# A change to a kernel

A Trainium2 kernel in raw Bass. Each change is traced through the code before it is run; then its result is given, and at the end why.

## The reference

~~~python
import numpy as np
import jax
import jax.numpy as jnp
def _softmax(x, axis=-1):
    return jax.nn.softmax(x, axis=axis)
def _gelu(x):
    return jax.nn.gelu(x, approximate=True)
def _silu(x):
    return jax.nn.silu(x)
def _sigmoid(x):
    return jax.nn.sigmoid(x)
def _layernorm(x, axis=-1, eps=1e-5):
    m = jnp.mean(x, axis=axis, keepdims=True)
    v = jnp.var(x, axis=axis, keepdims=True)
    return (x - m) / jnp.sqrt(v + eps)
def _scatter_add(tgt, idx, src, axis=0):
    return tgt.at[idx].add(src)
def _segment_sum(src, seg, n):
    return jax.ops.segment_sum(src, seg, n)
kernel_name = 'mk_adj_preln_d1_adj_128_438da9'
def setup_inputs(seed: int = 0):
    np.random.seed(seed)
    _w = jnp.asarray
    def _rec_inputs():
        import jax
        import jax.numpy as jnp
        _gk = jax.random.key(seed)
        x = 0.0002279 + 0.9999 * jax.random.normal(jax.random.fold_in(_gk, 1), (8192, 128), jnp.float32)
        _a = jax.random.bernoulli(jax.random.fold_in(_gk, 2), 0.000488281, (8192, 8192))
        adj = _a.astype(jnp.int32)
        return x, adj
    x, adj = _rec_inputs()
    def _L0_gnn_setup():
        import jax, jax.numpy as jnp
        import numpy as np
        N, D = (8192, 128)
        key = jax.random.key(seed)
        k1, k2, k3 = jax.random.split(key, 3)
        adj = jax.random.randint(k1, (N, N), 0, 2, dtype=jnp.int32)
        emb = jax.random.normal(k2, (N, D), dtype=jnp.float32)
        attn = jax.random.normal(k3, (2 * D, 1), dtype=jnp.float32)
        return {'adj': adj, 'emb': emb, 'attn': attn}
    _L0_gnn_all = _L0_gnn_setup()
    _L0_gnn_in = {k: v for k, v in _L0_gnn_all.items() if k in ('attn', )}
    del _L0_gnn_all
    return {
        "x": x,
        "adj": adj,
        "L0_gnn_attn": _L0_gnn_in["attn"],
    }
def reference(x, adj, L0_gnn_attn):
    import jax
    import jax.numpy as jnp
    def _L0_gnn_ref(adj, emb, attn):
        import jax, jax.numpy as jnp
        import numpy as np
        N, D = (8192, 128)
        d = emb.shape[1]
        s_i = emb @ attn[:d]
        s_j = emb @ attn[d:]
        e = jax.nn.leaky_relu(s_i + s_j.T, negative_slope=0.2)
        neg_inf = jnp.float32(-1000000000.0)
        e = e + jnp.where(adj > 0, jnp.float32(0.0), neg_inf)
        alpha = jax.nn.softmax(e, axis=1)
        return alpha @ emb
    h = jnp.maximum(_layernorm(x, axis=-1), 0.0)
    x = x + _L0_gnn_ref(adj, h, L0_gnn_attn)
    return x
_drawn_inputs = setup_inputs
def setup_inputs(seed=0):
    import zlib
    import numpy as np
    out = dict(_drawn_inputs(seed))
    spreads = {}
    factors = {}
    for name, (base, spread) in spreads.items():
        noise = np.random.default_rng([zlib.crc32(name.encode()), seed]).standard_normal(out[name].shape)
        drawn = base * np.exp(spread * noise) if base else spread * noise
        out[name] = jnp.asarray(drawn.astype(out[name].dtype))
    for name, factor in factors.items():
        out[name] = (out[name] * factor).astype(out[name].dtype)
    return out
~~~

## The kernel

This version passes the check below. Parts that the changes do not touch are left out, as marked.

~~~python
import concourse.bass as bass
from concourse import mybir
from contextlib import ExitStack
def graph_attention_kernel(nc: bass.Bass, x: bass.AP, adj: bass.AP, attn: bass.AP, out: bass.AP):
    fp32, bf16, i32, fp8 = mybir.dt.float32, mybir.dt.bfloat16, mybir.dt.int32, mybir.dt.float8e3
    ALU = mybir.AluOpType
    ACT = mybir.ActivationFunctionType
    AX = mybir.AxisListType
    ds = bass.ds
    P = 128
    N, D = x.shape
    TILES = N // P
    PAIRS = TILES // 2
    HALF = N // 2
    CHUNKS = 8
    WORDS = N // CHUNKS
    BANK = 512
    BANKS = WORDS // BANK
    QUARTERS = 4
    PART = WORDS // QUARTERS
    CAND = 8 * QUARTERS
    CODES = CAND * CHUNKS
    DIGITS = CHUNKS // 2
    HALVES = 5
    SHIFTS = [3 * (c // 2) + 2 * (c % 2) for c in range(CHUNKS)]
    EACH = sum(8 ** d for d in range(DIGITS)) * WORDS
    UNIT = 11.0
    LOW = -34
    MANTISSA = 23
    INDEX = 10
    EXPONENT = 255 << MANTISSA
    FIRST = 127 + INDEX
    EMPTY = WORDS - 0.5
    SKIP = float(2 ** 20)
    COLS = D + 4
    ONE, SJ, SI, ROW = D, D + 1, D + 2, D + 3
    REC = CAND + 2
    SLOTS = 12
    OWN = 4
# ... lines 40 to 42 left out
    CLOSING = 3
    BODY = PAIRS - CLOSING
# ... lines 45 to 54 left out
    IDS = 4
# ... lines 56 to 77 left out
    with ctx:
# ... lines 79 to 82 left out
        def sem(name):
            return ctx.enter_context(nc.semaphore(name))
        adj_ring = sb("adj_ring", [P, HALVES, HALF], i32)
        sign_ring = sb("sign_ring", [P, 4, HALF], fp8)
        h_all = sb("h_all", [P, TILES, COLS], fp32)
# ... lines 88 to 102 left out
        before = sb("before", [P, P], bf16)
# ... lines 104 to 107 left out
        code_mask = sb("code_mask", [P, CHUNKS], i32)
        fill = sb("fill", [P, SLOTS], fp32)
        floor = sb("floor", [P, 4, OWN], fp32)
# ... lines 111 to 117 left out
        cand = sb("cand", [P, 2, 2, REC], fp32)
        cand_i = sb("cand_i", [P, 2, CAND], i32)
        codes = terms[:, :, :].rearrange("p k d -> p (k d)")[:, 0:2 * CODES].bitcast(i32) \
            .rearrange("p (a w c) -> p a w c", a=2, c=CHUNKS)
        best = sb("best", [P, 4, OWN], fp32)
        unused = sb("unused", [P, SLOTS], fp32)
        chunk = sb("chunk", [P, SLOTS], i32)
        power = sb("power", [P, SLOTS], i32)
        offset = sb("offset", [P, SLOTS], fp32)
        near_id = sb("near_id", [P, IDS, SLOTS], i32)
        invalid = sb("invalid", [P, IDS, 4 * OWN], fp32)
        degree = sb("degree", [P, TILES, 2], fp32)
        fullest = sb("fullest", [P, 2], fp32)
        missing = sb("missing", [P, 2], fp32)
# ... lines 132 to 156 left out
        row_m = sb("row_m", [P, 2], i32)
# ... lines 158 to 166 left out
        severe = sb("severe", [P, TILES], bf16)
# ... lines 168 to 170 left out
        stats = hot_flat[:, 0:6 * TILES].rearrange("p (t k) -> p t k", k=6)
        over, crowded, in_list, spilled, severe_1, severe_no = (
            hot_flat[:, i * TILES:(i + 1) * TILES] for i in range(6))
        above = hot_flat[:, 6 * TILES:7 * TILES]
        far_rows = hot_flat[:, 7 * TILES:8 * TILES].bitcast(i32)
        codes_flat = codes[:, :, :, :].rearrange("p a w c -> p (a w c)").bitcast(fp32)
        mean, var, gap, rstd, shift = (codes_flat[:, i * TILES:(i + 1) * TILES] for i in range(5))
        codes_m = codes[:, 0, :, :]
# ... lines 179 to 185 left out
        far_tiles, far_parts = end(1, i32), end(1, i32)
        far_id, far_si, far_sj = end(1, i32), end(1, fp32), end(DB, fp32)
        far_run, far_old, far_part, far_new = end(1, fp32), end(1, fp32), end(1, fp32), end(1, fp32)
        far_neg, far_scale, far_inv = end(1, fp32), end(1, fp32), end(1, fp32)
        far_out, far_acc = end(D, fp32), end(ONE + 1, fp32)
# ... lines 191 to 198 left out
        lost = early(TILES, fp32)
# ... lines 200 to 210 left out
        lone_id = [home(1, i32) for home in homes]
        lone_x, lone_out = ([home(D, fp32) for home in homes] for _ in range(2))
        lone_acc = early(ONE + 1, fp32)
        far_x = end(D, fp32)
        lone_size = [TILES // n * e for n, e in zip(LONE_PARTS, LONE_CAP)]
# ... lines 216 to 218 left out
        assert early_taken[0] <= DEAD * D
        far_h = end(DB * COLS, fp32).rearrange("p (k c) -> p k c", k=DB)
        assert taken[0] <= HALF
        weight_d = end(CLOSING * 4 * OWN, fp32).rearrange("p (g k) -> p g k", g=CLOSING)
# ... lines 223 to 231 left out
        products = near[:, :, :, :].rearrange("p e k c -> p (e k c)")
        words = [pb(f"words{i}", [P, WORDS], fp32) for i in range(3)]
        rank = pb("rank", [P, BANK], fp32)
        listing = pb("listing", [P, BANK], fp32)
# ... lines 236 to 242 stand in the diff
        lone_rec = [rank[0:LONE_CAP[0], 76:77], words[1][0:LONE_CAP[1], BANK + 16:BANK + 17]]
        lone_spread = [rank[:, 448:448 + LONE_CAP[0]], words[0][:, BANK:BANK + LONE_CAP[1]]]
        lone_sum = [rank[0:LONE_CAP[0], 260:260 + ONE + 1], words[2][0:LONE_CAP[1], BANK:BANK + ONE + 1]]
        x_in = [sem(f"x_in{i}") for i in range(XC)]
# ... lines 247 to 265 left out
        extreme_spread = sem("extreme_spread")
        bounds_ready = sem("bounds_ready")
        table_out = sem("table_out")
        signed = sem("signed")
        packed = sem("packed")
# ... lines 271 to 276 stand in the diff
        keyed = sem("keyed")
        hot_ready = sem("hot_ready")
        listed = sem("listed")
        near_in = [sem(f"near_in{i}") for i in range(RING)]
        scoring = sem("scoring")
# ... lines 282 to 285 left out
        diagonal_ready = sem("diagonal_ready")
# ... lines 287 to 330 left out
        far_stored = sem("far_stored")
        far_free = sem("far_free")
        dve_passed = sem("dve_passed")
        pool_passed = sem("pool_passed")
        sp_passed = sem("sp_passed")
# ... lines 336 to 341 stand in the diff
        FIND_M = 13
        SCORE_M = 4
        MIX_M = 19
        SIZING = 11
        LONE_MARK = 6
# ... lines 347 to 349 left out
        MIXES = {p: [p - 2] for p in range(2, PAIRS)}
        block = ctx.enter_context(nc.Block())
        @block.sync
        def _(sp):
            for c in range(XC):
                sp.dma_start(x_all[:, c * XT:(c + 1) * XT, :], x_t[:, c * XT:(c + 1) * XT, :]).then_inc(x_in[c], 16)
                if c == 0:
                    sp.dma_start(attn_b[:, :], attn.rearrange("d o -> o d").broadcast_to([P, 2 * D])) \
                        .then_inc(attn_in, 16)
            def load_pair(p):
                for n in range(4 * p, 4 * p + 4):
                    if n >= HALVES:
                        sp.wait_ge(signed, n - HALVES + 1)
# ... lines 363 to 371 left out
            for p in range(2, PAIRS):
# ... lines 373 to 375 left out
            for g in range(PAIRS - 4, BODY + 1):
                store_pair(g)
            sp.wait_ge(sizes_ready, 2)
            tiles = sp.value_load(far_tiles[0:1, 0:1], min_val=1, max_val=TILES)
# ... lines 380 to 392 left out
        def _(pool):
# ... lines 394 to 399 left out
            nc.gpsimd.memset(place_w[:, :], UNIT).then_inc(consts, 1)
            pool.wait_ge(consts, 1)
            nc.gpsimd.memset(place_w[32:64, :], UNIT / 32)
            nc.gpsimd.iota(place[0:32, :], pattern=[[1, WORDS // 32], [0, 32]], base=0, channel_multiplier=0,
                           allow_small_or_imprecise_dtypes=True)
            nc.gpsimd.iota(place[32:64, :], pattern=[[0, WORDS // 32], [1, 32]], base=0, channel_multiplier=0,
                           allow_small_or_imprecise_dtypes=True).then_inc(consts, 1)
            pool.wait_ge(consts, 2)
            for d in range(DIGITS):
                nc.gpsimd.affine_select(out=pack_w[:, d, :], in_=pack_w[:, d, :], compare_op=ALU.not_equal,
                                        fill=2.0 ** -LOW * 8 ** d * WORDS, base=0, pattern=[[-1, P]],
                                        channel_multiplier=1)
            nc.gpsimd.affine_select(out=ident[:, :], in_=ident[:, :], compare_op=ALU.not_equal, fill=1.0,
                                    base=0, pattern=[[-1, P]], channel_multiplier=1)
            nc.gpsimd.affine_select(out=before[:, :], in_=ones[:, :], compare_op=ALU.is_gt, fill=0.0,
                                    base=0, pattern=[[1, P]], channel_multiplier=-1).then_inc(consts, 1)
            nc.gpsimd.memset(near[:, :, :, :], 0.0).then_inc(near_zeroed, 1)
            for c in range(CHUNKS):
                nc.gpsimd.memset(code_mask[:, c:c + 1], 2 ** SHIFTS[c] * WORDS + WORDS - 1)
            nc.gpsimd.memset(fill[:, :], SKIP)
            nc.gpsimd.memset(floor[:, :, :], EMPTY)
# ... lines 421 to 423 left out
            nc.gpsimd.iota(tile_no[:, :], pattern=[[1, TILES]], base=1, channel_multiplier=0,
                           allow_small_or_imprecise_dtypes=True)
            nc.gpsimd.iota(row_far[:, :], pattern=[[1, TILES]], base=int(FAR), channel_multiplier=TILES,
                           allow_small_or_imprecise_dtypes=True)
            nc.gpsimd.iota(h_all[:, :, ROW], pattern=[[1, TILES]], base=1, channel_multiplier=TILES,
# ... lines 429 to 432 left out
            nc.gpsimd.memset(fill[:, 0:1], float(WORDS // 2))
            nc.gpsimd.memset(fill[:, 2 * OWN:2 * OWN + 1], float(WORDS // 2))
            nc.gpsimd.memset(floor[:, 0, 0:1], -1.0)
            nc.gpsimd.memset(floor[:, 2, 0:1], -1.0)
            nc.gpsimd.memset(fresh[:, 0:1], NOTHING).then_inc(consts, 1)
            last = slice((XC - 1) * XT, TILES)
            pool.wait_ge(scaled, 2 * XC)
            for t in range((XC - 1) * XT, TILES):
                nc.gpsimd.tensor_scalar(h_all[:, t, 0:D], x_all[:, t, :], rstd[:, t:t + 1], shift[:, t:t + 1],
                                        ALU.mult, ALU.add).then_inc(pool_scaled, 1)
            pool.wait_ge(pool_scaled, XT)
            nc.gpsimd.tensor_scalar(h_all[:, last, 0:D], h_all[:, last, 0:D], 0.0, None, ALU.max).then_inc(h_last, 1)
            for c in range(XC):
                pool.wait_ge(scores_ready, 2 * c + 2)
                pool.dma_start(table_t[:, c * XT:(c + 1) * XT, :], h_all[:, c * XT:(c + 1) * XT, :]) \
                    .then_inc(table_out, 16)
            pool.wait_ge(h_mean_ready, 2)
            pool.dma_start(table[0:1, :], mean_row).then_inc(table_out, 16)
            pool.wait_ge(table_out, 16 * (XC + 1))
# ... lines 452 to 462 stand in the diff
                        bounds_check=last_code, oob_is_err=False).then_inc(near_in[p % RING], 16)
            def gather_m(m, slots):
                if slots[0] == 0:
                    pool.wait_ge(id_m_ready, m + 1)
                    if m > 0:
                        pool.wait_ge(mixed_m_ready, m)
                for k in slots:
# ... lines 470 to 473 left out
                if slots[-1] == DEEP - 1:
# ... lines 475 to 492 left out
            def store_lone(b):
                pool.wait_ge(lone_out_ready[b], 1)
                for e in range(2):
                    pool.wait_ge(stored[e], 16 * (((EARLY, PAIRS)[b] + 1 - e) // 2))
                pool.indirect_dma_start(
                    out=out, out_offset=bass.IndirectOffsetOnAxis(ap=lone_id[b][:, 0:1], axis=0),
                    in_=lone_out[b], in_offset=None,
                    bounds_check=last_row, oob_is_err=False).then_inc(lone_stored[b], 16)
# ... lines 501 to 507 stand in the diff
                if m >= 0 and p % SEG < len(DEEP_PARTS):
                    at = sum(DEEP_PARTS[:p % SEG])
                    gather_m(m, range(at, at + DEEP_PARTS[p % SEG]))
            gather_m(SEGS - 1, range(0, DEEP))
# ... lines 512 to 514 left out
            tiles = pool.value_load(far_tiles[0:1, 0:1], min_val=1, max_val=TILES)
            parts = pool.value_load(far_parts[0:1, 0:1], min_val=1, max_val=DC)
            for e in range(2):
                pool.wait_ge(stored[e], 16 * PAIRS // 2)
# ... lines 519 to 534 left out
        def _(act):
            act.wait_ge(consts, 1)
            def sign_tile(t, halves=(0, 1)):
                for h in halves:
# ... lines 539 to 543 left out
                    nc.scalar.activation(bytes_of, adj_ring[:, n % HALVES, :].rearrange("p (d r i) -> p d r i", r=2, i=WORDS),
                                         ACT.Sign, bias=half_neg[:, :], saturate=False,
                                         accum_out=degree[:, t, h:h + 1]).then_inc(signed, 1)
            def root_quarter(c):
                cs = slice(c * XT, (c + 1) * XT)
                act.wait_ge(setup, 5 * c + 5)
                nc.scalar.activation(rstd[:, cs], var[:, cs], ACT.Sqrt, bias=eps[:, :]).then_inc(std_ready, 1)
            def relu_quarter(c):
                act.wait_ge(scaled, 2 * c + 2)
                for t in range(c * XT, (c + 1) * XT):
                    nc.scalar.activation(h_all[:, t, 0:D], x_all[:, t, :], ACT.Relu,
# ... lines 555 to 562 left out
            def write_diagonals(g):
                i = g - BODY
# ... lines 565 to 567 left out
                for k in range(4 * OWN):
                    nc.scalar.activation(diagonal[:, i % 2, k, :], ident[:, :], ACT.Copy,
                                         scale=weight_d[:, i, k:k + 1]).then_inc(diagonal_ready, 1)
            def close_pair(g):
                act.wait_ge(closing_ready, g - BODY + 1)
                nc.scalar.activation(x_all[:, 2 * g:2 * g + 2, :].rearrange("p a d -> p (a d)"), closing[g - BODY], ACT.Copy) \
# ... lines 574 to 592 left out
            def exp_step(p):
                for g in MIXES.get(p, []):
                    exp_pair(g)
                for c in early_parts(p - 1 - FIRST_STEP):
                    exp_lone(0, c)
            for p in range(1, PAIRS):
                sign_tile(2 * p, (0,))
                exp_step(p - 1)
                sign_tile(2 * p, (1,))
# ... lines 602 to 609 stand in the diff
            close_pair(BODY)
            write_diagonals(BODY + 1)
            exp_lone(LAST, 0)
            close_pair(BODY + 1)
            store_pair(BODY + 1)
            exp_pair(BODY + 2)
            exp_lone(LAST, 1)
            write_diagonals(BODY + 2)
            close_pair(BODY + 2)
            store_pair(BODY + 2)
            act.wait_ge(sizes_ready, 2)
            tiles = act.value_load(far_tiles[0:1, 0:1], min_val=1, max_val=TILES)
# ... lines 622 to 634 left out
        def _(dve):
            nc.vector.memset(h_all[:, :, ONE:ONE + 1], 1.0).then_inc(ones_ready, 1)
            def stats_quarter(c):
                cs = slice(c * XT, (c + 1) * XT)
# ... lines 639 to 644 left out
                nc.vector.tensor_tensor(gap[:, cs], stats[:, cs, 1], stats[:, cs, 4], ALU.subtract).then_inc(setup, 1)
# ... lines 646 to 650 left out
                nc.vector.scalar_tensor_tensor(var[:, cs], var[:, cs], 1.0 / D, gap[:, cs], ALU.mult, ALU.add) \
                    .then_inc(setup, 1)
            def scale_quarter(c):
                cs = slice(c * XT, (c + 1) * XT)
# ... lines 655 to 659 left out
            def score_quarter(c, a):
# ... lines 661 to 669 left out
                prods = products[:, a * XT * D:(a + 1) * XT * D].rearrange("p (t d) -> p t d", d=D)
                nc.vector.tensor_tensor(
                    prods, h_all[:, c * XT:(c + 1) * XT, 0:D],
                    attn_b[:, a * D:(a + 1) * D].unsqueeze(1).broadcast_to([P, XT, D]), ALU.mult) \
                    .then_inc(products_ready, 1)
                dve.wait_ge(products_ready, 2 * c + a + 1)
                nc.vector.tensor_reduce(h_all[:, c * XT:(c + 1) * XT, (SI, SJ)[a]], prods, AX.X, ALU.add) \
                    .then_inc(scores_ready, 1)
            def max_tile(t):
# ... lines 679 to 682 left out
                for q in range(QUARTERS):
                    last = nc.vector.max(out=cand[:, p % 2, t % 2, 8 * q:8 * q + 8],
                                         in_=words[t % 3][:, q * PART:(q + 1) * PART])
                last.then_inc(maxed, 1)
            best_f = best[:, :, :].rearrange("p g k -> p (g k)")
            floor_f = floor[:, :, :].rearrange("p g k -> p (g k)")
            def find_pair(p):
                f = FIND * p
                e = p % 2
                dve.wait_ge(maxed, 2 * p + 2)
                nc.vector.tensor_scalar(cand_i[:, :, :], cand[:, e, :, 0:CAND], 1.0 / UNIT, 3.0 * EACH,
                                        ALU.mult, ALU.add).then_inc(find, 1)
                nc.vector.tensor_copy(cand[:, e, :, CAND:REC], h_all[:, 2 * p:2 * p + 2, SI:ROW + 1]).then_inc(find, 1)
                dve.wait_ge(find, f + 1)
                nc.vector.tensor_scalar(cand_i[:, :, :], cand_i[:, :, :], EACH, None, ALU.bitwise_xor).then_inc(find, 1)
                dve.wait_ge(find, f + 3)
                nc.vector.tensor_tensor(
                    codes[:, :, :, :].rearrange("p a w c -> p (a w) c"),
                    cand_i[:, :, :].rearrange("p a w -> p (a w)").unsqueeze(2).broadcast_to([P, 2 * CAND, CHUNKS]),
                    code_mask[:, :].unsqueeze(1).broadcast_to([P, 2 * CAND, CHUNKS]), ALU.bitwise_and) \
                    .then_inc(find, 1)
                nc.vector.tensor_copy(cand[:, e, :, 0:CAND], cand_i[:, :, :]).then_inc(find, 1)
                dve.wait_ge(find, f + 4)
                nc.vector.max(out=best_f[:, 0:8], in_=codes[:, 0, :, :].rearrange("p w c -> p (w c)"))
                nc.vector.max(out=best_f[:, 8:16], in_=codes[:, 1, :, :].rearrange("p w c -> p (w c)")) \
                    .then_inc(find, 1)
                dve.wait_ge(find, f + 5)
                least = cand[:, e, :, 0:CAND].rearrange("p a (q k) -> p a q k", k=8)[:, :, :, 7]
                nc.vector.tensor_reduce(fullest[:, :], least, AX.X, ALU.max).then_inc(find, 1)
                dve.wait_ge(find, f + 6)
                nc.vector.tensor_scalar(floor[:, 3::-2, ::-1], best[:, 1::2, :], EMPTY, None, ALU.max).then_inc(find, 1)
                dve.wait_ge(find, f + 8)
                nc.vector.tensor_tensor(invalid[:, p % IDS, :], best_f[:, :], floor_f[:, :], ALU.is_lt) \
                    .then_inc(find, 1)
                dve.wait_ge(find, f + 9)
                nc.vector.tensor_tensor(best[:, 1, :], best[:, 1, :], best[:, 3, ::-1], ALU.max).then_inc(find, 1)
                dve.wait_ge(find, f + 10)
                nc.vector.tensor_scalar(power[:, :], best_f[:, 0:SLOTS].bitcast(i32), EXPONENT, None,
                                        ALU.bitwise_and).then_inc(find, 1)
                nc.vector.scalar_tensor_tensor(unused[:, :], best_f[:, 0:SLOTS], EMPTY, fill[:, :],
                                               ALU.is_lt, ALU.mult).then_inc(find, 1)
                dve.wait_ge(find, f + 11)
                nc.vector.tensor_scalar(chunk[:, :], power[:, :], 2.0 / 3 / 2 ** MANTISSA, -2.0 / 3 * FIRST,
                                        ALU.mult, ALU.add).then_inc(find, 1)
                dve.wait_ge(find, f + 12)
                nc.vector.scalar_tensor_tensor(unused[:, :], unused[:, :], 1.0, best_f[:, 0:SLOTS],
                                               ALU.add, ALU.add).then_inc(find, 1)
                dve.wait_ge(find, f + 13)
                nc.vector.scalar_tensor_tensor(offset[:, :], chunk[:, :], float(WORDS), power[:, :].bitcast(fp32),
                                               ALU.mult, ALU.subtract).then_inc(find, 1)
                dve.wait_ge(find, f + 15)
                nc.vector.tensor_tensor(near_id[:, p % IDS, :], offset[:, :], unused[:, :], ALU.add) \
# ... lines 735 to 744 stand in the diff
                nc.vector.scalar_tensor_tensor(lacking[:, :], missing[:, :], 2.0, degree[:, ts, 0],
                                               ALU.mult, ALU.add).then_inc(flagging, 1)
                dve.wait_ge(flagging, f + 1)
                nc.vector.scalar_tensor_tensor(excess[:, ts], lacking[:, :], float(N - 16), degree[:, ts, 1],
                                               ALU.add, ALU.add).then_inc(flagging, 1)
# ... lines 750 to 753 left out
                nc.vector.scalar_tensor_tensor(listable[:, ts], fullest[:, :], EMPTY, curve[:, :],
                                               ALU.is_lt, ALU.mult).then_inc(flagging, 1)
# ... lines 756 to 758 left out
                nc.vector.tensor_scalar(flag[:, p % 2, :], listable[:, ts], 0.0, None, ALU.is_lt) \
# ... lines 760 to 768 left out
            def key_pair(p):
                ts = slice(2 * p, 2 * p + 2)
# ... lines 771 to 777 left out
            def mark_severe():
                dve.wait_ge(keyed, PAIRS)
                nc.vector.tensor_scalar(over[:, :], excess[:, :], 0.0, None, ALU.is_gt).then_inc(sizing, 1)
                nc.vector.tensor_scalar(in_list[:, :], key[:, :], 0.0, None, ALU.is_lt).then_inc(sizing, 1)
# ... lines 782 to 795 left out
            def size_loop():
                dve.wait_ge(severe_counted, 1)
                nc.vector.scalar_tensor_tensor(severe_no[:, :], rank[:, 0:TILES], 0.0, tile_no[:, :], ALU.is_gt, ALU.mult) \
                    .then_inc(sizing, 1)
                dve.wait_ge(sizing, 8)
                nc.vector.tensor_reduce(last_no[:, :], severe_no[:, :], AX.X, ALU.max).then_inc(sizing, 1)
                dve.wait_ge(sizing, 9)
                nc.vector.tensor_scalar(some[:, :], last_no[:, :], 1.0, float(DC - 1), ALU.min, ALU.mult) \
# ... lines 804 to 808 left out
            def score_pair(g):
                s = SCORE * g
                e = g % RING
                own = 2 * OWN
                dve.wait_ge(near_in[e], 16 * SLOTS * (g // RING) + 16 * SLOTS)
                nc.vector.tensor_scalar(score[:, 0:own], near[:, e, 0:own, SJ], h_all[:, 2 * g, SI:SI + 1], None,
                                        ALU.add).then_inc(scoring, 1)
                nc.vector.tensor_scalar(score[:, own:own + OWN], near[:, e, own:SLOTS, SJ],
                                        h_all[:, 2 * g + 1, SI:SI + 1], None, ALU.add).then_inc(scoring, 1)
                nc.vector.tensor_scalar(score[:, own + OWN:2 * own], near[:, e, own - 1:OWN - 1:-1, SJ],
                                        h_all[:, 2 * g + 1, SI:SI + 1], None, ALU.add).then_inc(scoring, 1)
                dve.wait_ge(scoring, s + 3)
                nc.vector.scalar_tensor_tensor(valid_score[:, :], invalid[:, g % IDS, :], NOTHING, score[:, :],
                                               ALU.mult, ALU.add).then_inc(scoring, 1)
                dve.wait_ge(scoring, s + 4)
                nc.vector.scalar_tensor_tensor(leaky[:, :], valid_score[:, :], 0.2, valid_score[:, :],
                                               ALU.mult, ALU.max).then_inc(scoring, 1)
                dve.wait_ge(scoring, s + 5)
                leaky_k = leaky[:, :].rearrange("p (a k) -> p a k", a=2)
                nc.vector.tensor_reduce(top[:, :], leaky_k, AX.X, ALU.max).then_inc(scoring, 1)
                dve.wait_ge(scoring, s + 6)
                nc.vector.tensor_tensor(below[:, g % 2, :].rearrange("p (a k) -> p a k", a=2), leaky_k,
                                        top[:, :].unsqueeze(2).broadcast_to([P, 2, own]), ALU.subtract) \
                    .then_inc(below_ready, 1)
            def weigh_mix(g):
# ... lines 834 to 836 left out
                nc.vector.tensor_reduce(total[:, :], weight_k, AX.X, ALU.add).then_inc(mixing, 1)
                dve.wait_ge(mixing, m + 1)
                nc.vector.reciprocal(inv[:, :], total[:, :]).then_inc(mixing, 1)
            def add_row(g, a):
                m = MIX * g + 2 + 3 * a
                e = g % RING
                own = 2 * OWN
                if a == 0:
# ... lines 845 to 848 left out
                    runs = [(slice(0, own), slice(0, own), slice(0, own))]
                else:
                    dve.wait_ge(mixing, m - 1)
                    runs = [(slice(own, SLOTS), slice(own, own + OWN), slice(0, OWN)),
                            (slice(own - 1, OWN - 1, -1), slice(own + OWN, 2 * own), slice(OWN, own))]
                for slots, weights, at in runs:
                    nc.vector.tensor_tensor(
                        terms[:, at, :], near[:, e, slots, 0:D],
                        weight[:, g % 2, weights].unsqueeze(2).broadcast_to([P, at.stop - at.start, D]), ALU.mult) \
                        .then_inc(mixing, 1)
                dve.wait_ge(mixing, m + len(runs))
                nc.vector.tensor_reduce(sums[:, a, :], terms[:, :, :].rearrange("p k d -> p d k"),
                                        AX.X, ALU.add).then_inc(mixing, 1)
                dve.wait_ge(mixing, m + len(runs) + 1)
                ins = nc.vector.scalar_tensor_tensor(x_all[:, 2 * g + a, :], sums[:, a, :], inv[:, a:a + 1],
                                                     x_all[:, 2 * g + a, :], ALU.mult, ALU.add)
# ... lines 865 to 870 stand in the diff
                dve.wait_ge(mixing, m + 1)
                nc.vector.reciprocal(inv[:, :], total[:, :]).then_inc(mixing, 1)
                dve.wait_ge(mixing, m + 2)
                nc.vector.tensor_tensor(weight_d[:, g - BODY, :].rearrange("p (a k) -> p a k", a=2), weight_k,
                                        inv[:, :].unsqueeze(2).broadcast_to([P, 2, 2 * OWN]), ALU.mult) \
                    .then_inc(weight_d_ready, 1)
            def find_deep(m):
# ... lines 878 to 881 left out
                nc.vector.tensor_copy(cand_m[:, :], listing[:, 0:CAND]).then_inc(find_m, 1)
                nc.vector.tensor_copy(si_m[:, :], listing[:, CAND:CAND + 1]).then_inc(find_m, 1)
                nc.vector.tensor_scalar(no_row_m[:, :], listing[:, CAND + 1:REC], 0.5, FAR, ALU.is_lt, ALU.mult) \
                    .then_inc(find_m, 1)
                dve.wait_ge(find_m, f + 3)
                nc.vector.scalar_tensor_tensor(row_m[:, m % 2:m % 2 + 1], listing[:, CAND + 1:REC], -1.0, no_row_m[:, :],
                                               ALU.add, ALU.add).then_inc(find_m, 1)
                nc.vector.tensor_tensor(
                    codes_m[:, :, :], cand_m[:, :].unsqueeze(2).broadcast_to([P, CAND, CHUNKS]),
                    code_mask[:, :].unsqueeze(1).broadcast_to([P, CAND, CHUNKS]), ALU.bitwise_and) \
# ... lines 892 to 901 left out
                nc.vector.tensor_scalar(unused_m[:, :], best_m[:, :], EMPTY, SKIP, ALU.is_lt, ALU.mult) \
                    .then_inc(find_m, 1)
                nc.vector.tensor_scalar(power_m[:, :], best_m[:, :].bitcast(i32), EXPONENT, None,
                                        ALU.bitwise_and).then_inc(find_m, 1)
# ... lines 906 to 908 left out
                nc.vector.tensor_scalar(chunk_m[:, :], power_m[:, :], 2.0 / 3 / 2 ** MANTISSA, -2.0 / 3 * FIRST,
                                        ALU.mult, ALU.add).then_inc(find_m, 1)
                dve.wait_ge(find_m, f + 12)
                nc.vector.scalar_tensor_tensor(offset_m[:, :], chunk_m[:, :], float(WORDS),
                                               power_m[:, :].bitcast(fp32), ALU.mult, ALU.subtract).then_inc(find_m, 1)
                dve.wait_ge(find_m, f + 13)
                nc.vector.tensor_tensor(id_m[:, :], offset_m[:, :], absent_m[:, :], ALU.add).then_inc(id_m_ready, 1)
            def score_deep(m):
# ... lines 917 to 927 left out
                nc.vector.tensor_reduce(top_m[:, :], leaky_m[:, :], AX.X, ALU.max).then_inc(scoring_m, 1)
                dve.wait_ge(scoring_m, s + 4)
                nc.vector.tensor_scalar(below_m[:, :], leaky_m[:, :], top_m[:, 0:1], None, ALU.subtract) \
                    .then_inc(below_m_ready, 1)
            def add_deep(m):
# ... lines 933 to 941 left out
                for k in range(DEEP):
                    acc = mixed_m[:, k % 2, :]
                    if k < 2:
                        ins = nc.vector.tensor_scalar(acc, near_m[:, k, 0:D], weight_nm[:, k:k + 1], None, ALU.mult)
# ... lines 946 to 956 left out
            def lone_mark(b):
# ... lines 958 to 969 left out
                nc.vector.tensor_tensor(lone_at[b], lonely[b], h_all[:, ts, ROW], ALU.mult).then_inc(lone[b], 1)
# ... lines 971 to 974 left out
            def lone_compact(b):
# ... lines 976 to 981 left out
                nc.vector.tensor_tensor(equal, h_all[:, ts, ROW].unsqueeze(1).broadcast_to(form),
                                        top.unsqueeze(2).broadcast_to(form), ALU.is_equal).then_inc(lone[b], 1)
# ... lines 984 to 987 left out
                nc.vector.tensor_reduce(lone_si[b], picks, AX.X, ALU.add).then_inc(lone[b], 1)
# ... lines 989 to 996 left out
                nc.vector.tensor_reduce(lone_few[b], lone_total[:, 0:LONE], AX.X, ALU.add).then_inc(lone[b], 1)
# ... lines 998 to 1027 left out
            def lone_part(b, c):
# ... lines 1029 to 1043 left out
                nc.vector.scalar_tensor_tensor(tiled, tiled, MASKED, lone_max[b].unsqueeze(1).broadcast_to(form),
                                               ALU.add, ALU.subtract).then_inc(lone_masked[b], 1)
# ... lines 1046 to 1054 left out
            def lone_end(b):
# ... lines 1056 to 1065 left out
                nc.vector.scalar_tensor_tensor(lone_out[b][0:e, :], total[:, 0:D], lone_inv[b][0:e, 0:1],
# ... lines 1067 to 1094 left out
            nc.vector.tensor_reduce(extreme[:, 0:1], h_all[:, :, SJ], AX.X, ALU.max).then_inc(extreme_ready, 1)
            nc.vector.tensor_reduce(extreme[:, 1:2], h_all[:, :, SJ], AX.X, ALU.min, negate=True) \
                .then_inc(extreme_ready, 1)
            dve.wait_ge(h_summed, 1)
            nc.vector.memset(mean_row[:, D:COLS], 0.0).then_inc(h_mean_ready, 1)
            nc.vector.tensor_scalar(mean_row[:, 0:D], listing[0:1, 0:D], 1.0 / N, None, ALU.mult) \
# ... lines 1101 to 1104 left out
            nc.vector.tensor_reduce(extreme_t[:, :], rank[0:2, 0:P], AX.X, ALU.max).then_inc(extreme_t_ready, 1)
            max_tile(1)
            find_pair(0)
# ... lines 1108 to 1114 left out
            nc.vector.tensor_scalar(above[:, :], h_all[:, :, SI], most[:, 0:1], None, ALU.is_gt) \
                .then_inc(bounds_ready, 1)
            dve.wait_ge(bounds_ready, 4)
            nc.vector.scalar_tensor_tensor(wild[:, :], h_all[:, :, SI], least_si[:, 0:1], above[:, :],
                                           ALU.is_lt, ALU.max).then_inc(bounds_ready, 1)
            flag_pair(0)
            for p in range(1, PAIRS):
# ... lines 1122 to 1155 stand in the diff
                    size_loop()
                    dve.sem_inc(far_used, 1)
                    break
                lone_step(p)
                for g in mixes:
                    add_row(g, 1)
                lone_close(p)
            score_pair(BODY + 2)
            lone_part(LAST, 1)
            weigh_pair(BODY + 2)
            dve.wait_ge(sizes_ready, 2)
            tiles = dve.value_load(far_tiles[0:1, 0:1], min_val=1, max_val=TILES)
            parts = dve.value_load(far_parts[0:1, 0:1], min_val=1, max_val=DC)
            dve.wait_ge(sizing, SIZING)
            with dve.Fori(0, tiles) as t:
                with dve.Fori(0, parts) as c:
# ... lines 1172 to 1180 left out
                    nc.vector.tensor_scalar(far_si[:, :], h_all[:, ds(t, 1), SI], 0.0, None, ALU.add) \
# ... lines 1182 to 1201 left out
                    nc.vector.tensor_reduce(far_part[:, :], far_masked, AX.X, ALU.max).then_inc(far_step, 1)
# ... lines 1203 to 1217 left out
                    nc.vector.scalar_tensor_tensor(far_out, far_acc[:, 0:D], far_inv[:, 0:1], far_x,
# ... lines 1219 to 1223 left out
        def _(pe):
            pe.wait_ge(consts, 3)
            def sum_quarter(c):
# ... lines 1227 to 1230 left out
                for t in range(c * XT, (c + 1) * XT):
                    last = nc.tensor.matmul(listing[0:1, 0:D], h_all[:, t, ONE:ONE + 1], h_all[:, t, 0:D],
                                            start=(t == 0), stop=(t == TILES - 1))
                if c == XC - 1:
                    last.then_inc(h_summed, 1)
            def pack_tile(t):
                at = words[t % 3]
                if t >= 3:
                    pe.wait_ge(maxed, t - 2)
# ... lines 1240 to 1242 left out
                for d in range(DIGITS):
# ... lines 1244 to 1246 left out
                    if d % (DIGITS // 2) == 0:
                        pe.wait_ge(signed, n + 1)
# ... lines 1249 to 1276 left out
            def mix_pair(g, rows=(0, 1)):
                i = g - BODY
                own = 2 * OWN
                pe.wait_ge(near_in[g % RING], 16 * SLOTS * (g // RING) + 16 * SLOTS)
                for a in rows:
                    at = closing[i][:, a * D:(a + 1) * D]
                    nc.tensor.matmul(at, ident[:, :], x_all[:, 2 * g + a, :], start=True, stop=False)
                    for k in range(own):
                        slot = k if a == 0 else own + k if k < OWN else SLOTS - 1 - k
                        pe.wait_ge(diagonal_ready, 4 * OWN * i + a * own + k + 1)
                        last = nc.tensor.matmul(at, diagonal[:, i % 2, a * own + k, :], near[:, g % RING, slot, 0:D],
                                                start=False, stop=(k == own - 1))
                if rows[-1] == 1:
                    last.then_inc(closing_ready, 1)
# ... lines 1291 to 1298 left out
            def lone_spreads(b):
                pe.wait_ge(lone_hot_ready[b], LONE)
                pe.wait_ge(lone[b], LONE_MARK + (LONE_HOT, 4)[b])
                for k in range(LONE):
                    nc.tensor.matmul(lone_spread[b], lone_si[b][:, k:k + 1].broadcast_to([P, P]), lone_hot[b][:, k, :],
# ... lines 1304 to 1308 left out
            def lone_matmuls(b, c):
                e = LONE_CAP[b]
                lt = TILES // LONE_PARTS[b]
# ... lines 1312 to 1319 left out
                for k in range(lt):
                    last = nc.tensor.matmul(lone_sum[b], part[:, k * e:(k + 1) * e], h_all[:, c * lt + k, 0:ONE + 1],
# ... lines 1322 to 1334 left out
            nc.tensor.matmul(rank[:, 128:130], extreme_t[:, 0:1].broadcast_to([2, P]), ident[0:2, 0:2],
# ... lines 1336 to 1341 left out
            for p in range(2, PAIRS):
# ... lines 1343 to 1345 left out
                if p == PAIRS - 1:
                    rank_pair(p - 1)
                pack_tile(2 * p + 1)
                if p < PAIRS - 1:
# ... lines 1350 to 1352 left out
                if p >= FIRST_STEP - 1:
                    pe.wait_ge(keyed, p)
                if p == FIRST_STEP - 1:
                    lone_ranks(0)
                if p == FIRST_STEP:
# ... lines 1358 to 1371 stand in the diff
                .then_inc(severe_counted, 1)
            lone_matmuls(LAST, 0)
            mix_pair(BODY + 2)
            pe.wait_ge(pair_mixed, PAIRS)
            pe.wait_ge(sizes_ready, 2)
            tiles = pe.value_load(far_tiles[0:1, 0:1], min_val=1, max_val=TILES)
            parts = pe.value_load(far_parts[0:1, 0:1], min_val=1, max_val=DC)
            with pe.Fori(0, tiles) as t:
                with pe.Fori(0, parts) as c:
                    pe.wait_ge(far_own_ready, DC * t + c + 1)
                    pe.sem_inc(pe_passed, 1)
                    for k in range(DB):
                        last = nc.tensor.transpose(far_t[:, k * P:(k + 1) * P],
                                                   far_sj[:, k:k + 1].broadcast_to([P, P]), ident[:, :])
# ... lines 1386 to 1420 left out
~~~

## The check

Each version is built for the chip and then run in the instruction-level simulator with its race detector on. The run must end, and the outputs must be finite and agree with the reference within bounds. A version can fail by a data race, a semaphore race, a deadlock, NaN or inf, wrong values, a read of memory that it has not written, or a refusal by the build. The simulator fills memory that was never written with NaN and refuses most reads of bytes that still belong to an earlier tile.

## Change 1, to the kernel above

~~~diff
--- before.py
+++ after.py
@@ -236,7 +236,7 @@
         far_t = words[0][:, 0:DW]
         far_u = words[1][:, 0:DW]
         far_sum = words[2][:, 0:ONE + 1]
-        closing = [words[i][:, 0:2 * D] for i in range(CLOSING)]
+        closing = [words[(TILES - 3 + i) % 3][:, 0:2 * D] for i in range(CLOSING)]
         place_at = rank[:, 256:258]
         lone_total = rank[:, TILES:TILES + 8]
         lone_rank = [rank[:, 72:72 + LONE], words[1][:, BANK:BANK + LONE]]
@@ -271,6 +271,8 @@
         maxed = sem("maxed")
         find = sem("find")
         near_id_ready = sem("near_id_ready")
+        find_own = sem("find_own")
+        own_id_ready = sem("own_id_ready")
         flagging = sem("flagging")
         flags_ready = sem("flags_ready")
         ranked = sem("ranked")
@@ -336,6 +338,7 @@
         act_passed = sem("act_passed")
         pe_passed = sem("pe_passed")
         FIND = 16
+        FIND_B = 15
         FLAG = 6
         SCORE = 6
         MIX = 8
@@ -452,11 +455,14 @@
             last_code = pool.to_reg(N)
             last_row = pool.to_reg(N - 1)
             pool.sem_inc(far_free, 1)
-            def gather_pair(p):
-                pool.wait_ge(near_id_ready, p + 1)
+            def gather_pair(p, slots=range(SLOTS)):
+                if slots[-1] < OWN:
+                    pool.wait_ge(own_id_ready, 1)
+                else:
+                    pool.wait_ge(near_id_ready, p + 1)
                 if p >= RING:
                     pool.wait_ge(pair_mixed, p - RING + 1)
-                for k in range(SLOTS):
+                for k in slots:
                     pool.indirect_dma_start(
                         out=near[:, p % RING, k, :], out_offset=None, in_=table,
                         in_offset=bass.IndirectOffsetOnAxis(ap=near_id[:, p % IDS, k:k + 1], axis=0),
@@ -501,7 +507,11 @@
             for p in range(PAIRS):
                 if p >= SEG and p % SEG == DEEP_MIX:
                     store_m(p // SEG - 1)
-                gather_pair(p)
+                if p < PAIRS - 1:
+                    gather_pair(p)
+                else:
+                    gather_pair(p, range(0, OWN))
+                    gather_pair(p, range(OWN, SLOTS))
                 if p == FIRST_STEP + 2:
                     load_lone(0)
                 m = p // SEG - 1
@@ -602,8 +612,9 @@
                 sign_tile(2 * p + 1, (0,))
                 if p >= SEG and p % SEG == DEEP_MIX:
                     exp_m(p // SEG - 1)
+                if p == PAIRS - 1:
+                    exp_step(PAIRS - 1)
                 sign_tile(2 * p + 1, (1,))
-            exp_step(PAIRS - 1)
             act.wait_ge(signed, 4 * PAIRS)
             write_diagonals(BODY)
             exp_pair(BODY + 1)
@@ -735,10 +746,81 @@
                     .then_inc(near_id_ready, 1)
                 nc.vector.tensor_reduce(missing[:, :], invalid[:, p % IDS, :].rearrange("p (a k) -> p a k", a=2),
                                         AX.X, ALU.add).then_inc(find, 1)
+            def find_row_a():
+                p = PAIRS - 1
+                e = p % 2
+                dve.wait_ge(maxed, 2 * p + 1)
+                nc.vector.tensor_scalar(cand_i[:, 0, :], cand[:, e, 0, 0:CAND], 1.0 / UNIT, 3.0 * EACH,
+                                        ALU.mult, ALU.add).then_inc(find_own, 1)
+                nc.vector.tensor_copy(cand[:, e, :, CAND:REC], h_all[:, 2 * p:2 * p + 2, SI:ROW + 1]).then_inc(find_own, 1)
+                dve.wait_ge(find_own, 1)
+                nc.vector.tensor_scalar(cand_i[:, 0, :], cand_i[:, 0, :], EACH, None, ALU.bitwise_xor) \
+                    .then_inc(find_own, 1)
+                dve.wait_ge(find_own, 3)
+                nc.vector.tensor_tensor(
+                    codes[:, 0, :, :], cand_i[:, 0, :].unsqueeze(2).broadcast_to([P, CAND, CHUNKS]),
+                    code_mask[:, :].unsqueeze(1).broadcast_to([P, CAND, CHUNKS]), ALU.bitwise_and) \
+                    .then_inc(find_own, 1)
+                nc.vector.tensor_copy(cand[:, e, 0, 0:CAND], cand_i[:, 0, :]).then_inc(find_own, 1)
+                dve.wait_ge(find_own, 4)
+                nc.vector.max(out=best_f[:, 0:8], in_=codes[:, 0, :, :].rearrange("p w c -> p (w c)")) \
+                    .then_inc(find_own, 1)
+                dve.wait_ge(find_own, 6)
+                slot_ids(p, slice(0, OWN), find_own, 6, own_id_ready)
+            def find_row_b():
+                p = PAIRS - 1
+                f = FIND * p
+                e = p % 2
+                dve.wait_ge(maxed, 2 * p + 2)
+                nc.vector.tensor_scalar(cand_i[:, 1, :], cand[:, e, 1, 0:CAND], 1.0 / UNIT, 3.0 * EACH,
+                                        ALU.mult, ALU.add).then_inc(find, 1)
+                dve.wait_ge(find, f + 1)
+                nc.vector.tensor_scalar(cand_i[:, 1, :], cand_i[:, 1, :], EACH, None, ALU.bitwise_xor).then_inc(find, 1)
+                dve.wait_ge(find, f + 2)
+                nc.vector.tensor_tensor(
+                    codes[:, 1, :, :], cand_i[:, 1, :].unsqueeze(2).broadcast_to([P, CAND, CHUNKS]),
+                    code_mask[:, :].unsqueeze(1).broadcast_to([P, CAND, CHUNKS]), ALU.bitwise_and) \
+                    .then_inc(find, 1)
+                nc.vector.tensor_copy(cand[:, e, 1, 0:CAND], cand_i[:, 1, :]).then_inc(find, 1)
+                dve.wait_ge(find, f + 3)
+                nc.vector.max(out=best_f[:, 8:16], in_=codes[:, 1, :, :].rearrange("p w c -> p (w c)")) \
+                    .then_inc(find, 1)
+                dve.wait_ge(find, f + 4)
+                dve.wait_ge(find_own, 5)
+                least = cand[:, e, :, 0:CAND].rearrange("p a (q k) -> p a q k", k=8)[:, :, :, 7]
+                nc.vector.tensor_reduce(fullest[:, :], least, AX.X, ALU.max).then_inc(find, 1)
+                dve.wait_ge(find, f + 5)
+                nc.vector.tensor_scalar(floor[:, 3::-2, ::-1], best[:, 1::2, :], EMPTY, None, ALU.max).then_inc(find, 1)
+                dve.wait_ge(find, f + 7)
+                nc.vector.tensor_tensor(invalid[:, p % IDS, :], best_f[:, :], floor_f[:, :], ALU.is_lt) \
+                    .then_inc(find, 1)
+                dve.wait_ge(find, f + 8)
+                nc.vector.tensor_tensor(best[:, 1, :], best[:, 1, :], best[:, 3, ::-1], ALU.max).then_inc(find, 1)
+                dve.wait_ge(find, f + 9)
+                slot_ids(p, slice(OWN, SLOTS), find, f + 9, near_id_ready)
+                nc.vector.tensor_reduce(missing[:, :], invalid[:, p % IDS, :].rearrange("p (a k) -> p a k", a=2),
+                                        AX.X, ALU.add).then_inc(find, 1)
+            def slot_ids(p, ks, steps, n, ready):
+                nc.vector.tensor_scalar(power[:, ks], best_f[:, ks].bitcast(i32), EXPONENT, None,
+                                        ALU.bitwise_and).then_inc(steps, 1)
+                nc.vector.scalar_tensor_tensor(unused[:, ks], best_f[:, ks], EMPTY, fill[:, ks],
+                                               ALU.is_lt, ALU.mult).then_inc(steps, 1)
+                dve.wait_ge(steps, n + 1)
+                nc.vector.tensor_scalar(chunk[:, ks], power[:, ks], 2.0 / 3 / 2 ** MANTISSA, -2.0 / 3 * FIRST,
+                                        ALU.mult, ALU.add).then_inc(steps, 1)
+                dve.wait_ge(steps, n + 2)
+                nc.vector.scalar_tensor_tensor(unused[:, ks], unused[:, ks], 1.0, best_f[:, ks],
+                                               ALU.add, ALU.add).then_inc(steps, 1)
+                dve.wait_ge(steps, n + 3)
+                nc.vector.scalar_tensor_tensor(offset[:, ks], chunk[:, ks], float(WORDS), power[:, ks].bitcast(fp32),
+                                               ALU.mult, ALU.subtract).then_inc(steps, 1)
+                dve.wait_ge(steps, n + 5)
+                nc.vector.tensor_tensor(near_id[:, p % IDS, ks], offset[:, ks], unused[:, ks], ALU.add) \
+                    .then_inc(ready, 1)
             def flag_pair(p):
                 f = FLAG * p
                 ts = slice(2 * p, 2 * p + 2)
-                dve.wait_ge(find, FIND * p + FIND)
+                dve.wait_ge(find, FIND * p + (FIND if p < PAIRS - 1 else FIND_B))
                 if p > 0:
                     dve.wait_ge(flags_ready, p)
                 dve.wait_ge(signed, 4 * p + 4)
@@ -865,6 +947,7 @@
                 ins.then_inc(pair_mixed if a == 1 else mixing, 1)
             def weigh_pair(g):
                 m = MIX * BODY + 2 * (g - BODY)
+                dve.wait_ge(signed, 4 * PAIRS - 1)
                 dve.wait_ge(weight_ready, g + 1)
                 weight_k = weight[:, g % 2, :].rearrange("p (a k) -> p a k", a=2)
                 nc.vector.tensor_reduce(total[:, :], weight_k, AX.X, ALU.add).then_inc(mixing, 1)
@@ -1122,34 +1205,42 @@
                 mixes = MIXES.get(p, [])
                 m = p // SEG - 1
                 lone_begin(p)
+                if p == PAIRS - 1:
+                    weigh_pair(BODY)
                 max_tile(2 * p)
                 if p in (1, PAIRS - 1):
                     key_pair(p - 1)
+                if p == PAIRS - 1:
+                    find_row_a()
                 if m >= 0 and p % SEG == DEEP_MIX:
                     score_deep(m)
                 for g in mixes:
-                    score_pair(g)
+                    if g < BODY:
+                        score_pair(g)
                 if m >= 0 and p % SEG == DEEP_MIX:
                     add_deep(m)
                 max_tile(2 * p + 1)
                 if 1 < p < PAIRS - 1:
                     key_pair(p - 1)
-                find_pair(p)
                 if p < PAIRS - 1:
+                    find_pair(p)
                     for g in mixes:
                         weigh_mix(g)
                         add_row(g, 0)
+                else:
+                    find_row_b()
                 flag_pair(p)
+                if p == PAIRS - 2:
+                    score_pair(BODY)
                 if m >= 0 and p % SEG == 0:
                     find_deep(m)
                 if p == PAIRS - 1:
+                    score_pair(BODY + 1)
                     lone_mark(LAST)
                     key_pair(p)
-                    weigh_pair(BODY)
+                    weigh_pair(BODY + 1)
                     lone_compact(LAST)
-                    score_pair(BODY + 1)
                     find_deep(SEGS - 1)
-                    weigh_pair(BODY + 1)
                     lone_bounds(LAST)
                     lone_part(LAST, 0)
                     mark_severe()
@@ -1358,14 +1449,15 @@
                     lone_spreads(0)
                 for c in early_parts(p - FIRST_STEP - 2):
                     lone_matmuls(0, c)
+            pe.wait_ge(maxed, TILES - 2)
+            mix_pair(BODY, (0,))
             rank_pair(PAIRS - 1)
             pe.wait_ge(maxed, TILES)
             pe.wait_ge(keyed, PAIRS)
             lone_ranks(LAST)
             list_pair(PAIRS - 1)
-            mix_pair(BODY, (0,))
+            mix_pair(BODY, (1,))
             lone_spreads(LAST)
-            mix_pair(BODY, (1,))
             mix_pair(BODY + 1)
             pe.wait_ge(severe_ready, 1)
             nc.tensor.matmul(rank[:, 0:TILES], ones[:, :], severe[:, :], start=True, stop=True) \
~~~

### Trace

1. Hunks in order.
 - `closing[i]` moves to `words[(61+i)%3]`, which gives words[1], words[2], words[0].
 - Semaphores `find_own` and `own_id_ready` are new, with `FIND_B = 15`.
 - `gather_pair` takes slots. Pair 31 is split into slots 0..3 and 4..11.
 - ScalarE's `exp_step(31)` moves ahead of sign half 127.
 - `find_row_a`, `find_row_b` and `slot_ids` replace `find_pair(31)`. They write cand_i, cand, codes, best, floor, fullest, invalid, power, chunk, unused, offset, near_id and missing.
 - `flag_pair(31)` waits for 31·16+15.
 - `weigh_pair` gains a wait `signed >= 127`.
 - VectorE order: score_pair(29) goes to the end of p=30, weigh_pair(29) to the start of p=31, and score_pair(30) after flag_pair(31).
 - TensorE: row 0 of mix_pair(29) moves before rank_pair(31), and row 1 before lone_spreads.

2. PSUM. Tile t uses words[t%3], so tile 61 is words[1], 62 is words[2] and 63 is words[0]. WORDS=1024 is two banks. closing[0] is columns 0..255 of words[1], in its first bank. Its last reader is the max of tile 61, which `pe.wait_ge(maxed, TILES - 2)` = 62 covers. While TensorE writes there, VectorE may be reading words[2] and words[0], which are other banks. closing[1] and closing[2] are written after `maxed, TILES`. The lone views of words[0..2] all start at BANK or beyond it, in the second bank, so neither bits nor banks are shared with the closings. Row 1's `start=True` clears the bits of row 0's bank, but row 0's group has already ended and the data stay.

3. find_row_a counts on find_own:
 - 1 scale, 2 tail copy; wait 1; 3 xor; wait 3; 4 codes, 5 copy; wait 4; 6 max; wait 6.
 - slot_ids with n=6: 7 power, 8 unused; wait 7; 9 chunk; wait 8; 10 unused; wait 9; 11 offset; wait 11; then near_id and own_id_ready.
 Every read has its producer behind a wait. The near_id input `unused` is count 10, below 11.
 Is own data final this early? The later merge writes only `best[:, 1, :]`, flat 4..7, so flat 0..3 match what find_pair would have used, and fill[0:4] is unchanged.

4. find_row_b counts from f=496: 1 scale, 2 xor, 3 codes, 4 copy, 5 max, 6 fullest, 7 floor, 8 invalid, 9 merge. slot_ids with n=f+9 gives 10 power, 11 unused, 12 chunk, 13 unused and 14 offset, then near_id_ready; missing is 15. Waits: fullest needs copies f+4 and find_own 5; floor needs max f+5; invalid needs f+7; merge needs f+8; power needs f+9; offset needs chunk f+12; near_id needs f+14. The total of 15 equals FIND_B, so flag_pair(31) passes. Row a's best came before, under find_own 6.

5. Does row a overwrite something live? `codes` lies over `terms`. The last terms reader is the reduce in add_row(28,1) at the end of p=30, and `dve.wait_ge(mixing, m + len(runs) + 1)` waits for it. cand_i, power and unused of pair 30 were finished before flag_pair(30)'s wait for find 31·16. The tail copy touches cand[:,1,1,32:34], while max_tile(63) writes columns 0..31. TensorE's older list read of cand[:,1] must be over before max_tile(62) writes the same buffer; that wait is in lines left out. near_id slot 3 was last read by gather 27, whose DMAs score_pair(27) awaited in full.

6. Gather. range(0,4)[-1]=3 is below OWN, so it waits own_id_ready 1; range(4,12) waits near_id_ready 32. Together they make 12 DMAs, 192 counts, the amount score_pair(31) waits for. The skill's DMA page says that only full completion counts prove landing. Here only the full total is awaited, so partial fills mislead no wait. The pair_mixed threshold is 32-RING. Pairs 0..28 are mixed by the end of p=30, which covers RING of 3 or more; RING's value is not printed.

7. Deadlock at the early weigh_pair(29). VectorE blocks before max_tile(62) until signed reaches 127 and weight_ready 30. ScalarE at p=31 signs 124, does exp_step(30), signs 125 and 126, then runs exp_pair(29). With four sign-ring slots, half 126 replaces half 122 of tile 61, whose maximum VectorE took at p=30. exp_pair(29) needs below_ready 30, now posted at p=30 by score_pair(29). That score needs gather 29, issued after near_id_ready 30 and pair_mixed 30-RING, and 28 pairs are mixed by then. Could exp_step(31) hold an exp_lone waiting on later VectorE work? It takes early_parts(30-FIRST_STEP), while TensorE's loop ends at early_parts(29-FIRST_STEP). A part there would never be multiplied in the printed loop, so the list should be empty. The cycle is not formed.

8. Remaining waits at the tail. TensorE waits keyed 31 (key_pair(30), after max_tile(62)), then diagonals 1..8. ScalarE writes those after signed 128 and weight_d_ready, both reachable without TensorE's rank_pair(31). flag_pair(31) then frees rank_pair. score_pair(30) needs gather 30, issued ahead of pair 31. weigh_pair(30) needs exp_pair(30), which precedes close_pair(29) on ScalarE. TensorE reaches mix_pair(29,(1,)) after lone_ranks, whose lone_mark and key_pair(31) come earlier on VectorE. No loop remains.

9. Scoring and mixing counts. The order of scores is still 28, 29, 30, 31, so SCORE·g holds. Mixing stands at 8·29=232 when weigh_pair(29) starts; it adds 2, and weigh_pair(30) uses m=234. below[1] for pair 29 replaces pair 27, whose exp is finished because weight_ready 29 was seen in weigh_mix(28). invalid slots 1, 2 and 3 hold pairs 29, 30 and 31, all distinct. In weigh_pair(29), inv is rewritten only after the reduce finished, which follows add_row(28,1)'s reader on the FIFO engine.

10. Aliases of the early weight_d and diagonal writes. weight_d comes from `end(...)`, bounded by HALF, so it probably overlays one adj_ring half. After signed 127 only half 127, slot 127%5=2, is still being read. A region in slot 0, 1, 3 or 4 is free, and slot 1 (half 126) would need exactly the new threshold. Its offset is in lines left out. diagonal's placement is left out too. If it lay over sign_ring, the early diagonals could meet unpacked tiles 62 and 63, since weight_d_ready no longer implies maxed 64. The printed `act.wait_ge(signed, 4 * PAIRS)` is the guard suited to an adj_ring half. Neither suspicion is supported by a printed line.

11. Weighing. Counts, slices and cross-engine order agree, and no printed line yields a fault. The riskiest new access is weigh_pair(29)'s early write of weight_d, closed by `dve.wait_ge(signed, 4 * PAIRS - 1)` if the region is not slot 2. After it comes the early write to words[1], closed by `pe.wait_ge(maxed, TILES - 2)`. The forecast is a pass, with a race on an unseen alias as the residual risk.

Verdict before the run: it passes the check (chance of passing: 80 in 100).

### Result

The version passed the check. It also gave the right result on a Trainium2 chip.

## Why change 1 passed

A near version failed with a data race:

~~~text
PsumBankConflict: PSUM bank conflict (core 0): DVE READ(words0) and the earlier PE WRITE(words0) both use PSUM bank 0, partitions 0-31, and nothing orders them: the earlier instruction is PE instruction #913 and engine DVE is only synchronized with PE instructions through #905.
Prior Instruction I-6746 :  PE Matmult wait:S[diagonal_ready]>=5 out=[dt.float32@words0_set:[[1024, 128], [1, 128]]] in=[dt.float32@near_set+3696:[[4752, 128], [1, 128]], dt.float32@adj_ring_set+12800:[[20480, 128], [1, 128]]] start_tensor_calc=False stop_tensor_calc=False tile_size=(128, 128) tile_position=(0, 0) 
[cut]
~~~

From that version to this one:

~~~diff
--- before.py
+++ after.py
@@ -237,5 +237,5 @@
         far_u = words[1][:, 0:DW]
         far_sum = words[2][:, 0:ONE + 1]
-        closing = [words[i][:, 0:2 * D] for i in range(CLOSING)]
+        closing = [words[(TILES - 3 + i) % 3][:, 0:2 * D] for i in range(CLOSING)]
         place_at = rank[:, 256:258]
         lone_total = rank[:, TILES:TILES + 8]
@@ -1450,4 +1450,5 @@
                 for c in early_parts(p - FIRST_STEP - 2):
                     lone_matmuls(0, c)
+            pe.wait_ge(maxed, TILES - 2)
             mix_pair(BODY, (0,))
             rank_pair(PAIRS - 1)
~~~

The easiest place to break was the early `mix_pair(BODY, (0,))`, which now writes `closing[0]` before tile 63's maximum is known to be taken. In the near version `closing[0]` was `words[0]`. Tile 63 also uses `words[63 % 3]`, which is words[0], and `pack_tile(63)` stands before the mix on TensorE. VectorE's maximum of tile 63 could still be reading that bank. The message names a DVE read of words0 against PE #913, a matmul waiting for `diagonal_ready` 5. VectorE is synchronized only through PE #905. The reader is likely `max_tile(63)`.

Two lines differ. `closing = [words[(TILES - 3 + i) % 3]...` moves `closing[0]` to words[1], whose last tile is 61. `pe.wait_ge(maxed, TILES - 2)` waits for 62, so that tile's maximum is done. The wait in `pack_tile(63)`, `maxed` 61, covers only tiles up to 60, but `keyed` 31, which TensorE waits for before the mix, already covers tile 61. `closing[1]` and `closing[2]` are written after `pe.wait_ge(maxed, TILES)`.

The rule that two engines may not touch one PSUM bank in the same partitions unordered comes from the message. The Trainium skill's PSUM page says the same by bank × quadrant. In the kernel before the change the words[0] mapping was safe, because every `mix_pair` came after `maxed` 64.

The trace in hindsight. Step 2 decided it: it gave words[1] and tile 61, which is the point the near version lacked. Step 11 put weight_d first and words[1] second; the near run points at the second.

Step 10 left weight_d and diagonal open, and step 6 left RING. The message prints them in part: near has 4752 = 3·12·132 elements, so RING is 3 and gather 31 waits for `pair_mixed` 29, as step 6 required. The diagonal operand lies in `adj_ring_set` at 12800 = 3·4096 + 512, so not over sign_ring. The offset of weight_d stays unprinted; the pass shows no race on it. Step 5's wait on the older list read and step 9's "was seen in weigh_mix(28)" rest on left-out lines, and step 7's "should be empty" is a guess.

To carry over. When a matmul that reuses a PSUM buffer moves ahead of the wait for all its readers, find the last tile in that buffer by its modulo, and check that the remaining wait counts that tile's reader.
